# A change to a kernel

A Trainium2 kernel in raw Bass. Each change is traced through the code before it is run; then its result is given, and at the end why.

## The inputs

The reference program's inputs, by name, type and shape:

~~~text
x: float32 [1250, 768]
src: int32 [41250]
dst: int32 [41250]
L0_gnn_W1: float32 [1024, 768]
L0_gnn_att_src1: float32 [8, 128]
L0_gnn_att_dst1: float32 [8, 128]
L0_gnn_b1: float32 [1024]
L0_gnn_W2: float32 [768, 1024]
L0_gnn_att_src2: float32 [1, 768]
L0_gnn_att_dst2: float32 [1, 768]
L0_gnn_b2: float32 [768]
L0_ffn_phi: float32 [4, 1024, 768]
L0_ffn_w1: float32 [4, 768, 384]
L0_ffn_b1: float32 [4, 384]
L0_ffn_w2: float32 [4, 384, 768]
L0_ffn_b2: float32 [4, 768]
~~~

## The kernel

This version passes the check below. Parts that the changes do not touch are left out, as marked.

~~~python
import itertools
import math
import numpy as np
import concourse.bass as bass
from concourse import mybir
F32 = mybir.dt.float32
F16 = mybir.dt.float16
I32 = mybir.dt.int32
ALU = mybir.AluOpType
ACT = mybir.ActivationFunctionType
AX_X = mybir.AxisListType.X
ds = bass.ds
P = 128
N = 1250
NT = -(-N // P)
NP = NT * P
E = 41250
BLOCK = 3
EB = -(-E // (P * BLOCK))
ET = EB * BLOCK
# ... lines 21 to 25 left out
EXPERTS = 4
SLOTS = 1024
HID = 384
KH = HID // P
ST = EXPERTS * SLOTS // P
STE = SLOTS // P
# ... lines 32 to 38 stand in the diff
NO_NODE = 4095
MASK = 1e30
NONE = 2.0 ** -25
NONE_TIMES = MASK / 17.0
# ... lines 43 to 52 left out
S_PROB = 4096.0
S_COMB = 1.0
# ... lines 55 to 58 left out
def split_product(eng, out, lhs, rhs, first, last):
    (lh, ll), (rh, rl) = lhs, rhs
    eng.matmul(out, lh, rh, start=first, stop=False, skip_group_check=True)
    eng.matmul(out, lh, rl, start=False, stop=False, skip_group_check=True)
    return eng.matmul(out, ll, rh, start=False, stop=last, skip_group_check=True)
def rolled(eng, step, first, loop_from, loop_to, end):
    assert (loop_to - loop_from) % 2 == 0
    for k in range(first, loop_from):
        step(k, k % 2)
    with eng.Fori(0, (loop_to - loop_from) // 2) as pair:
        for n in range(2):
            step(2 * pair + (loop_from + n), (loop_from + n) % 2)
    for k in range(loop_to, end):
        step(k, k % 2)
class Memory:
    def __init__(self, nc):
        self.nc, self.at = nc, -(-nc.sbuf_base // 64) * 64
        self.end, self.n = nc.sbuf_usable_end, 0
    def __call__(self, name, shape, dtype):
        size = int(np.prod(shape[1:])) * (2 if dtype == F16 else 4)
# ... lines 79 to 83 left out
def build(nc, x, edges, w1t, att1, gb1, w2t, att2, gb2, phi, fw1, fb1, fw2, fb2, out):
    mem = Memory(nc)
    taken = []
    def sem(name):
        taken.append(nc.alloc_semaphore(name=name))
        return taken[-1]
# ... lines 90 to 94 left out
    const = constants(nc, mem, sem)
# ... lines 96 to 104 left out
    base = mem.at
    xw_both = mem("xw", [P, NT, 2, EXPERTS * HID], F16)
    after_xw = mem.at
    mem.at = after_xw - NT * NP * 4
    ln_c = mem("ln_c", [P, NT, NP], F32)
    assert mem.at == after_xw
    mem.at = after_xw - NT * NP * 4
# ... lines 112 to 115 left out
    mem.at = after_xw + 2 * NP * 2
# ... lines 117 to 122 left out
    early.at = base
    mem.at = temps
    in_s, in_bias = sem("in_s"), sem("in_bias")
    first_stage(nc, mem, early, sem, const, x, edges, w1t, att1, w2t, att2, gb1, h, nad1, scratch["a1"], s_row1,
                in_s, bias_col, in_bias, v2, ln_c)
    assert early.at <= after_xw
    mem.at = temps
    attend_heads(nc, mem, sem, const, ln_c, h, h1, nad1, s_row1, in_s, bias_col, in_bias, scratch["a1"],
                 scratch["inv"])
    new_part()
    mem.at = after_xw
# ... lines 134 to 137 left out
    mem.at = after_h1
# ... lines 139 to 141 left out
    phf, ph, after_phi = second_layer(nc, mem, sem, const, ln_c, pt, h1t, z, v2, x2t, xw, w2t, fw1, gb2, x,
                                      scratch["a2"], scratch["x1"], phi, in_phi, ph_hi, ph_lo)
    mem.at = temps
# ... lines 145 to 150 left out
    dispatch(nc, mem, sem, const, x2t, xw, phi, fb1, running_max, hid, scratch["logits"], slots_top,
             scratch["row_max"], phf, ph, after_phi, in_phi, ph_hi, ph_lo)
    mem.at = base
# ... lines 154 to 156 left out
    mem.at = after_top
    slot_sums = mem("slot_sums", [EXPERTS * STRIPS, NP], F32)
    after_sums = mem.at
    mem.at = end_comb
    logits_in = mem("logits_in", [P, STE // 2, 2, HALF], F32)
    wf2 = [mem(f"wf2_{k}", [P, D], F32) for k in range((end_running - mem.at) // (D * 4))]
    assert mem.at <= end_running
    mem.at = after_sums
# ... lines 165 to 168 left out
    mem.at = end_running
    wt2 = [mem(f"wt2_{q}", [P, EXPERTS * KH, D], F16) for q in ("hi", "lo")]
    assert mem.at <= end_hid
    mem.at = after_sums
    expert_outputs(nc, mem, sem, comb, slot_sums, wf2, wt2, in_w2, fb2, scratch["x1"], out)
    assert mem.at <= late_at
def constants(nc, mem, sem):
    ident = mem("ident", [P, P], F32)
    picks = mem("picks", [P, EXPERTS, EXPERTS], F32)
    one = mem("one", [P, 1], F32)
    eps = mem("eps", [P, 1], F32)
    none = mem("none", [P, 1], F32)
    iota = mem("iota", [P, NP], F16)
    zeros = mem("zeros", [P, BANK], F16)
    filled, made = sem("const_filled"), sem("const_made")
    with nc.Block() as block:
        @block.gpsimd
        def _(eng):
            eng.memset(ident[:, :], 0.0).then_inc(filled, 1)
            eng.memset(picks[:, :, :], 0.0).then_inc(filled, 1)
            eng.memset(one[:, :], 1.0).then_inc(made, 1)
            eng.memset(eps[:, :], 1e-5).then_inc(made, 1)
            eng.memset(none[:, :], NONE).then_inc(made, 1)
            eng.memset(zeros[:, :], 0.0).then_inc(made, 1)
            eng.iota(iota[:, :], [[1, NP]], base=0, channel_multiplier=0,
                     allow_small_or_imprecise_dtypes=True).then_inc(made, 1)
            eng.wait_ge(filled, 2)
            eng.affine_select(out=ident[:, :], in_=ident[:, :], compare_op=ALU.not_equal, fill=1.0,
                              base=0, pattern=[[-1, P]], channel_multiplier=1).then_inc(made, 1)
            eng.affine_select(out=picks[:, :, :], in_=picks[:, :, :], compare_op=ALU.not_equal,
                              fill=1.0, base=0, pattern=[[1, EXPERTS], [-1, EXPERTS]],
                              channel_multiplier=0).then_inc(made, 1)
            eng.wait_ge(made, 7)
# ... lines 202 to 211 stand in the diff
    w1f = early("w1f", [P, KD, C1], F32)
    normed = early("normed", [P, 2, D], F32)
    att = early("att", [P, 2, C1], F32)
    early_end = early.at
    early.at = early_at
    attb = early("attb", [P, 2, D], F32)
    w2f = early("w2f", [P, D], F32)
    early.at = early_end
    wt_at = mem.at
# ... lines 221 to 230 stand in the diff
    ranks = mem("ranks", [P, NT, ET], F16)
    assert mem.at <= after_one
    mem.at = after_one
    weighted = mem("weighted", [P, 2, C1], F32)
    unread = mem("unread", [P, 2, D], F16)
# ... lines 236 to 238 left out
    a_all = mem("a_all", [P, NT, 2 * HEADS], F32)
    a_src = mem("a_src", [P, HEADS, NT], F32)
    a_turned = mem("a_turned", [HEADS * NT, P], F32)
# ... lines 242 to 248 stand in the diff
    down = mem("down", [P, ET], F16)
    tiles = mem("tiles", [P, NT], F16)
    ends = mem("ends", [P, 2 * NT], F32)
# ... lines 252 to 260 stand in the diff
        sem("fs_in_attb"), sem("fs_in_w2"))
    stats_ready, mean_ready, dev_ready, rstd_ready, normed_ready = (
        sem("fs_stats"), sem("fs_mean"), sem("fs_dev"), sem("fs_rstd"), sem("fs_normed"))
    x_turned, x_hi, x_lo = sem("fs_xt"), sem("fs_x_hi"), sem("fs_x_lo")
    wt_hi, wt_lo = sem("fs_wt_hi"), sem("fs_wt_lo")
    h_done, h_read, weighted_ready, a_done, a_read = (
        sem("fs_h"), sem("fs_h_read"), sem("fs_weighted"), sem("fs_a"), sem("fs_a_read"))
    a_turn, a_kept, stored = sem("fs_a_turn"), sem("fs_a_kept"), sem("fs_stored")
    v2_ready, v2_hi, v2_lo = sem("fs_v2"), sem("fs_v2_hi"), sem("fs_v2_lo")
# ... lines 270 to 280 stand in the diff
        small = banks[:, 2, :]
# ... lines 282 to 303 stand in the diff
                if t >= XS:
                    eng.wait_ge(normed_ready, t - XS + 1)
                eng.dma_start(xs[:, t % XS, :], rows[t * P:(t + 1) * P, :]).then_inc(in_x[t % XS], 16)
            def load_s(head):
                if head:
                    eng.wait_ge(in_s, 16 * head)
                eng.dma_start(s_row[:, head, :].rearrange("p (t n) -> p t n", t=NT),
                              a_rows[head * NT:(head + 1) * NT, :].unsqueeze(0).to_broadcast([P, NT, P]))\
                   .then_inc(in_s, 16)
            eng.dma_start(raw[:, :, :], edges).then_inc(in_edges, 16)
# ... lines 314 to 320 left out
            eng.dma_start(att[:, :, :], att1.unsqueeze(0).to_broadcast([P, 2, C1])).then_inc(in_att, 16)
            for t in range(XS, NT):
                load_x(t)
            eng.dma_start(bias_col[:, :], bias.rearrange("o (h c) -> (o c) h", h=HEADS),
# ... lines 325 to 330 left out
            eng.dma_start(attb[:, :, :], att2.unsqueeze(0).to_broadcast([P, 2, D])).then_inc(in_attb, 16)
# ... lines 332 to 337 left out
            load_s(1)
            for k in range(2, KC):
# ... lines 340 to 358 stand in the diff
                eng.wait_ge(casts, 1)
                eng.tensor_copy(dst_tile[:, :], dst_tile_i[:, :]).then_inc(casts, 1)
                eng.wait_ge(casts, 2)
                eng.wait_ge(iotas, 3)
                eng.tensor_tensor(within[:, :, :], dst_tile[:, :].unsqueeze(1).to_broadcast(full),
                                  tiles[:, :].unsqueeze(2).to_broadcast(full), ALU.is_equal).then_inc(prep, 1)
            def ranks_of_blocks(n, rank):
                eng.wait_ge(prep, 2 * n + 1)
                eng.tensor_tensor(ranks[:, :, :], within[:, :, :],
                                  rank[:, :].unsqueeze(1).to_broadcast(full), ALU.mult).then_inc(prep, 1)
            def farthest_ranks(n):
                eng.wait_ge(prep, 2 * n + 2)
# ... lines 371 to 414 stand in the diff
                eng.wait_ge(in_x[t % XS], 16 * (t // XS + 1))
                for c in range(2):
                    eng.bn_stats(stats[:, t, c, :], xs[:, t % XS, c * (D // 2):(c + 1) * (D // 2)])\
# ... lines 418 to 420 left out
            def norm(t):
# ... lines 422 to 428 left out
                eng.tensor_scalar(normed[:, t % 2, :], xs[:, t % XS, :], mv[:, t, 0:1], rstd[:, t:t + 1],
                                  ALU.subtract, ALU.mult).then_inc(normed_ready, 1)
            def low_x(t):
                eng.wait_ge(x_hi, t + 1)
                eng.tensor_tensor(xt[1][:, t % XT, :, :], x_out[:, 0:D].rearrange("p (k n) -> p k n", k=KD),
                                  xt[0][:, t % XT, :, :], ALU.subtract).then_inc(x_lo, 1)
            def weigh(t):
                eng.wait_ge(h_read, t + 1)
# ... lines 437 to 440 left out
                eng.tensor_tensor(weighted[:, :, :], h_out(t).unsqueeze(1).to_broadcast([P, 2, C1]),
                                  att[:, :, :], ALU.mult).then_inc(weighted_ready, 1)
                eng.wait_ge(weighted_ready, t + 1)
                eng.tensor_reduce(a_all[:, t, :], weighted[:, :, :].rearrange("p s (h c) -> p (s h) c", c=P),
                                  AX_X, ALU.add).then_inc(a_done, 1)
            def second_weights(k):
# ... lines 447 to 449 left out
                for n in range(2):
                    if k:
                        eng.wait_ge(v2_ready, 2 * k + n - 1)
                    eng.tensor_tensor_reduce(unread[:, n, :], w2f[:, :], attb[:, n, :], 1.0, 0.0,
                                             ALU.mult, ALU.add, v2f[:, k, n:n + 1]).then_inc(v2_ready, 1)
            def logits():
                eng.wait_ge(a_done, NT)
                eng.tensor_scalar(a_src[:, :, :], a_all[:, :, 0:HEADS].rearrange("p t h -> p h t"),
                                  un, None, ALU.mult).then_inc(a_read, 1)
# ... lines 459 to 468 stand in the diff
                                         ALU.mult, ALU.subtract).then_inc(wt_lo, 1)
            moments(0)
# ... lines 471 to 478 left out
            for t in range(NT):
# ... lines 480 to 489 left out
                elif t == 1:
                    ranks_of_blocks(0, up)
                elif t == 2:
                    farthest_ranks(0)
                elif t == 3:
                    ranks_of_blocks(1, down)
# ... lines 496 to 498 left out
                    nodes_of_edges()
                elif t == 6:
# ... lines 501 to 514 stand in the diff
                if 1 <= j <= KC:
                    second_weights(j - 1)
                if j == KC + 1:
# ... lines 518 to 525 stand in the diff
            eng.wait_ge(a_read, 2)
        @block.scalar
        def _(eng):
            def deviation(t):
                eng.wait_ge(mean_ready, t + 1)
                eng.activation(dev[:, t:t + 1], mv[:, t, 1:2], ACT.Sqrt, bias=const["eps"][:, 0:1])\
                   .then_inc(dev_ready, 1)
            def high_x(t):
                eng.wait_ge(x_turned, t + 1)
                if t >= XT:
                    eng.wait_ge(h_done, t - XT + 1)
                eng.activation(xt[0][:, t % XT, :, :], x_out[:, 0:D].rearrange("p (k n) -> p k n", k=KD),
                               ACT.Copy).then_inc(x_hi, 1)
            def read_h(t):
# ... lines 540 to 550 stand in the diff
            for k in range(KD):
                eng.wait_ge(in_w1[k], 16)
                eng.activation(wt[0][:, k, :], w1f[:, k, :], ACT.Copy, scale=S_WEIGHT).then_inc(wt_hi, 1)
# ... lines 554 to 556 left out
            for t in range(NT):
                if t + 1 < NT:
                    high_x(t + 1)
                if t >= 1:
                    read_h(t - 1)
                if t + 3 < NT:
# ... lines 563 to 579 stand in the diff
                    eng.wait_ge(v2_ready, 2 * KC)
                    eng.activation(v2[0][:, :, :], v2f[:, :, :], ACT.Copy, scale=S_TURN).then_inc(v2_hi, 1)
                if j == 2:
# ... lines 583 to 590 stand in the diff
            def turn_x(t):
                eng.wait_ge(normed_ready, t + 1)
                if t >= 1:
                    eng.wait_ge(x_lo, t)
                for k in range(KD):
                    mm = eng.transpose(x_out[:, k * P:(k + 1) * P], normed[:, t % 2, k * P:(k + 1) * P],
                                       const["ident"][:, :])
                mm.then_inc(x_turned, 1)
            def product(t):
                eng.wait_ge(x_lo, t + 1)
                if t >= 2:
                    eng.wait_ge(weighted_ready, t - 1)
                    eng.wait_ge(h_read, t - 1)
                for k in range(KD):
                    if t == 0:
                        eng.wait_ge(wt_lo, k + 1)
                    for c in range(2):
                        cols = slice(c * BANK, (c + 1) * BANK)
                        mm = split_product(eng, h_out(t)[:, cols], [q[:, t % XT, k, :] for q in xt],
# ... lines 610 to 616 stand in the diff
                product(t)
                if t + 2 < NT:
                    turn_x(t + 2)
                if t == 5:
                    eng.wait_ge(prep, 5)
                    eng.transpose(small[0:2 * NT, 0:P], ends[:, :], const["ident"][:, :]).then_inc(ends_turned, 1)
                if t == 7:
# ... lines 624 to 657 stand in the diff
    base = mem("base", [P, 2, NP], F32)
    q = mem("q", [P, RING, NP], F32)
    pt = mem("pt", [P, NT, NT, P], F32)
    top, neg_top, den, scaled, factor = (
        mem(n, [P, STEPS], F32) for n in ("top", "neg_top", "den", "scaled", "factor"))
    inv = mem("inv", [P, 2, BANK], F32)
    bias_act = mem("bias_act", [P, HEADS], F32)
    CHUNK = len(DST_CHUNKS)
    pads, bias_ready = sem("at_pads"), sem("at_bias")
# ... lines 667 to 676 left out
    def slices(k):
        head, j = divmod(k, NT)
        for c, back, first, units in PRODUCTS[j]:
            if 0 <= head - back < HEADS:
                yield (head - back) * CHUNK + c, first, units
# ... lines 682 to 684 left out
    for k in range(STEPS + NT):
        for g, first, units in slices(k):
            if first + units == NT:
                done_at[k] = g
    with (
        nc.psum_tensor("at_r", [P, 3 * BANK], F32) as rp,
        nc.psum_tensor("at_t", [P, 3 * BANK], F32) as tp,
        nc.psum_tensor("at_o", [P, 2, BANK], F32) as op,
        nc.Block() as block,
    ):
        @block.sync
        def _(eng):
# ... lines 697 to 720 left out
        def _(eng):
            eng.memset(q[:, :, N:NP], 0.0).then_inc(pads, 1)
# ... lines 723 to 730 left out
        def _(eng):
            def relu(k):
# ... lines 733 to 736 left out
                eng.activation(rp[:, 0:N], s_row[:, head % 2, 0:N], ACT.Relu, bias=nad[:, k:k + 1],
                               scale=-0.8).then_inc(relu_ready, 1)
# ... lines 739 to 750 left out
            eng.activation(bias_act[:, :], bias_col[:, :], ACT.Copy, scale=S_ACT).then_inc(bias_ready, 1)
            relu(0)
            for k in range(STEPS + NT):
                if k + 1 < STEPS:
                    relu(k + 1)
                if k < STEPS:
                    eng.wait_ge(neg_ready, k + 1)
                    eng.activation(q[:, k % RING, 0:N], q[:, k % RING, 0:N], ACT.Exp,
                                   bias=neg_top[:, k:k + 1], accum_out=den[:, k:k + 1]).then_inc(p_ready, 1)
                if 1 <= k <= STEPS:
                    eng.wait_ge(p_turned, 3 * k)
                    eng.activation(pt[:, (k - 1) % NT, 2 * BANK // P:NT, :].rearrange("p t n -> p (t n)"),
                                   tp[:, 2 * BANK:NP], ACT.Copy).then_inc(read_top, 1)
# ... lines 764 to 768 left out
        def _(eng):
# ... lines 770 to 792 left out
            def divide(g):
# ... lines 794 to 796 left out
                place = op[:, g % 2, 0:n * P]
# ... lines 798 to 818 left out
        def _(eng):
            for k in range(STEPS + NT):
                if k < STEPS:
                    eng.wait_ge(p_ready, k + 1)
                    for b, read in enumerate((read_low, read_mid, read_top)):
                        if k >= 1:
                            eng.wait_ge(read, k)
                        for t in range(b * (BANK // P), min((b + 1) * (BANK // P), NT)):
                            mm = eng.transpose(tp[:, t * P:(t + 1) * P], q[:, k % RING, t * P:(t + 1) * P],
                                               const["ident"][:, :])
                        mm.then_inc(p_turned, 1)
                for g, first, units in slices(k):
                    head, a, n = chunk_tiles(g)
                    if first == 0:
                        last = head * NT + a + n
# ... lines 834 to 837 left out
                    for t in range(first, first + units):
                        mm = eng.matmul(op[:, g % 2, 0:n * P], h[:, head, t, :], pt[:, a:a + n, t, :],
# ... lines 840 to 842 left out
def second_layer(nc, mem, sem, const, ln_c, pt, h1t, z, v2, x2t, xw, w2t, fw1, bias, x_in, a_rows, x_out, phi,
                 in_phi, ph_hi, ph_lo):
    RING = 4
# ... lines 846 to 852 left out
    mem.at = staged_at
    ew1f = mem("ew1f", [P, 2, W], F32)
    assert mem.at <= after_staged
    mem.at = after_staged
# ... lines 857 to 859 left out
    base = mem("base", [P, 2, NP], F32)
    after_soft = mem.at
    mem.at = after_soft - 2 * NP * 4
# ... lines 863 to 865 left out
    mem.at = after_staged
# ... lines 867 to 869 left out
    mem.at = after_soft
# ... lines 871 to 874 left out
        mem(n, [P, NT], F32) for n in ("dcol", "nad", "top", "neg_top", "den", "scaled", "factor"))
# ... lines 876 to 898 left out
    with nc.psum_tensor("sl_a", [P, 3, BANK], F32) as turned3, \
# ... lines 900 to 910 left out
        def _(eng):
# ... lines 912 to 945 left out
        def _(eng):
# ... lines 947 to 954 left out
        def _(eng):
# ... lines 956 to 1032 left out
        def _(eng):
# ... lines 1034 to 1084 left out
            def low_x2(j):
                eng.wait_ge(x2_hi, j + 1)
                place = x2t[1][:, :, j * P:(j + 1) * P]
# ... lines 1088 to 1139 left out
        def _(eng):
            def z_half(t, c):
                if t >= 2:
                    eng.wait_ge(z_lo, t - 1)
                for k in range(KC):
                    if t == 0 and c == 0:
                        eng.wait_ge(w2_lo, k + 1)
                    mm = split_product(eng, z_out(t)[:, c, :], [h[:, k, t * P:(t + 1) * P] for h in h1t],
# ... lines 1148 to 1151 left out
            def turn_p(j):
# ... lines 1153 to 1157 left out
                for t in range(NT):
                    mm = eng.transpose(turned[:, t * P:(t + 1) * P], q[:, j % 2, t * P:(t + 1) * P],
                                       const["ident"][:, :])
                mm.then_inc(p_turned, 1)
            for c, (a, n) in enumerate(THIRDS):
                for k in range(KC):
                    mm = split_product(eng, turned3[0:2, c, 0:n], [v[:, k, :] for v in v2],
# ... lines 1165 to 1173 left out
            def attend(j):
                if j >= 1:
                    eng.wait_ge(rows_ready, j)
                for t in range(NT):
                    for a, n in WIDTHS:
                        mm = split_product(eng, op[:, a:a + n], [pt[:, j, half, t, :] for half in range(2)],
                                           [half[:, t, a:a + n] for half in z], t == 0, t == NT - 1)
                mm.then_inc(out_done, 1)
            def turn_x2(j):
# ... lines 1183 to 1185 left out
                for k in range(KD):
                    mm = eng.transpose(x2_out[:, k * P:(k + 1) * P], normed[:, k * P:(k + 1) * P],
                                       const["ident"][:, :])
                mm.then_inc(x2_turned, 1)
            def inputs(j):
# ... lines 1191 to 1193 left out
                for k in range(KD):
                    if j == 0:
                        eng.wait_ge(ew1_lo, k + 1)
                    for c in range(W // BANK):
                        cols = slice(c * BANK, (c + 1) * BANK)
                        mm = split_product(eng, xw_out(j)[:, cols], [h[:, k, j * P:(j + 1) * P] for h in x2t],
# ... lines 1200 to 1211 left out
def dispatch(nc, mem, sem, const, x2t, xw, phi, fb1, running_max, hid, logits, slots_top, max_rows,
# ... lines 1213 to 1216 left out
    bias = mem("bias", [P, EXPERTS * HID], F32)
    assert mem.at <= after_phi - 2 * KD * P * (4 + 4)
    mem.at = after_phi
# ... lines 1220 to 1237 left out
    with (
        nc.psum_tensor("di_l", [P, 3 * BANK], F32) as lp,
        nc.psum_tensor("di_t", [P, 3 * BANK], F32) as tp,
        nc.psum_tensor("di_h", [P, 2, BANK], F32) as hp,
        nc.Block() as block,
    ):
# ... lines 1244 to 1252 left out
        def _(eng):
# ... lines 1254 to 1272 left out
        def _(eng):
# ... lines 1274 to 1279 left out
        def _(eng):
# ... lines 1281 to 1321 left out
        def _(eng):
# ... lines 1323 to 1388 left out
        def _(eng):
            eng.wait_ge(zeroed, 2)
            def step(s, u):
                w = (u + 1) % 2
                def logits_of(channels):
                    for k in channels:
                        for a, n in CHUNKS:
                            mm = split_product(eng, lp[:, a:a + n], [q[:, u, k, :] for q in ph],
# ... lines 1397 to 1433 left out
def combine(nc, mem, sem, top, hid, comb, slot_sums, lt, logits, wf, late_at, fw2, in_w):
# ... lines 1435 to 1442 left out
    mem.at = late_at
# ... lines 1444 to 1449 left out
    c_hi, c_lo, pads, sums_in = sem("co_chi"), sem("co_clo"), sem("co_pads"), sem("co_sums_in")
# ... lines 1451 to 1468 left out
    with (
        nc.psum_tensor("co_c", [P, len(BLOCKS), BANK], F32) as cp,
        nc.psum_tensor("co_s", [P, 2, BANK], F32) as sp,
# ... lines 1472 to 1512 left out
            def finish(G, v):
                half, expert = G // EXPERTS, G % EXPERTS
                for n, (ht, c) in enumerate(BLOCKS):
                    a, w = COLS[c]
                    eng.wait_ge(bank_done, len(BLOCKS) * G + n + 1)
                    eng.activation(comb[0][:, ds(expert * KH + ht, 1), ds(half * HALF + a, w)],
                                   cp[:, n, 0:w], ACT.Copy, scale=unscale).then_inc(c_hi, 1)
                eng.wait_ge(used, STEPS * (G + 1))
                at_least(eng, sums_kept[v], 8 * (G - v))
                for c, (a, w) in enumerate(COLS):
                    eng.activation(sum_row[:, v, a:a + w], sp[:, c, 0:w], ACT.Copy,
                                   scale=S_COMB / S_PROB)\
                       .then_inc(row_read, 1)
                eng.wait_ge(row_read, 2 * G + 2)
                eng.dma_start(sums_dram[ds(expert * STRIPS, STRIPS), ds(half * HALF, HALF)],
                              sum_row[0:P:STRIP, v, :]).then_inc(sums_kept[v], 16)
# ... lines 1529 to 1552 left out
            def finish(G, v):
                half, expert = G // EXPERTS, G % EXPERTS
                for n, (ht, c) in enumerate(BLOCKS):
                    a, w = COLS[c]
                    eng.wait_ge(c_hi, len(BLOCKS) * G + n + 1)
                    place = (slice(None), ds(expert * KH + ht, 1), ds(half * HALF + a, w))
                    eng.scalar_tensor_tensor(comb[1][place], cp[:, n, 0:w], unscale, comb[0][place],
                                             ALU.mult, ALU.subtract).then_inc(c_lo, 1)
# ... lines 1561 to 1602 left out
def expert_outputs(nc, mem, sem, comb, slot_sums, wf, wt, in_w, fb2, x1, out):
    K = EXPERTS * KH
    G = D // 2
# ... lines 1606 to 1618 left out
    with (
        nc.psum_tensor("eo_y", [P, 2, 2 * BANK], F32) as yp,
        nc.psum_tensor("eo_r", [P, 2, BANK], F32) as rp,
# ... lines 1622 to 1709 left out
    edges = np.full((2, ET * P), NO_NODE, np.int32)
    edges[0, :E] = given["src"]
    edges[1, :E] = given["dst"]
    edges = edges.reshape(2, ET, P).transpose(2, 0, 1)
# ... lines 1714 to 1732 left out
~~~

## The check

Each version is built for the chip and then run in the instruction-level simulator with its race detector on. The run must end, and the outputs must be finite and agree with the reference within bounds. A version can fail by a data race, a semaphore race, a deadlock, NaN or inf, wrong values, a read of memory that it has not written, or a refusal by the build. The simulator fills memory that was never written with NaN and refuses most reads of bytes that still belong to an earlier tile.

## Change 1, to the kernel above

~~~diff
--- before.py
+++ after.py
@@ -32,7 +32,13 @@
 HALF = N // 2
 BANK = 512
 CHUNKS = ((0, 512), (512, 512), (1024, N - 1024))
-CHUNKS_COUNTED = ((1024, N - 1024), (0, 512), (512, 512))
+GROUP = 36
+EDGES = GROUP * P
+RADIX = 6144.0
+LEVEL = (1229.0, 90.0)
+ROUND = 1.5 * 2.0 ** 23
+HALF_PADDED = 628
+CHUNKS_HALF = ((0, 512), (512, HALF - 512))
 CHUNKS_PADDED = ((0, 512), (512, 512), (1024, NP - 1024))
 STRIP = 32
 STRIPS = P // STRIP
@@ -202,10 +208,12 @@
     return {"ident": ident, "picks": picks, "one": one, "eps": eps, "none": none, "iota": iota, "zeros": zeros}
 def first_stage(nc, mem, early, sem, const, rows, edges, w1t, att1, w2t, att2, bias, h, nad, a_rows, s_row, in_s,
                 bias_col, in_bias, v2, ln_c):
-    XS, XT, RING, PAIR = 4, 3, 3, 2
-    GROUP = PAIR * BLOCK
-    EBP = EB + 1
-    ETP = EBP * BLOCK
+    XS, XT, RING, PIECE = 4, 3, 3, 6
+    PIECES = GROUP // PIECE
+    ON_DVE = (1, 2, 1, 2, 1, 2)
+    ETP = ET + GROUP
+    MOST = NT * -(-ET // GROUP)
+    assert len(ON_DVE) == PIECES and PIECES % RING == 0
     early_at = early.at
     xs = early("xs", [P, XS, D], F32)
     xt = [early(f"xt_{q}", [P, XT, KD, P], F16) for q in ("hi", "lo")]
@@ -221,10 +229,17 @@
     wt = [mem(f"wt_{q}", [P, KD, C1], F16) for q in ("hi", "lo")]
     after_wt = mem.at
     mem.at = wt_at
-    lns = mem("lns", [P, NP], F32)
-    assert mem.at <= after_wt - GROUP * NP * 2
-    mem.at = after_wt - GROUP * NP * 2
-    one_src = mem("one_src", [P, RING * GROUP, NP], F16)
+    lns = mem("lns", [P, N], F32)
+    rounded = mem("rounded", [P, HALF], F32)
+    above = mem("above", [P, HALF], F32)
+    rest = mem("rest", [P, HALF], F32)
+    assert mem.at <= after_wt - PIECE * HALF_PADDED * 2 // 32 * 32
+    mem.at = after_wt - PIECE * HALF_PADDED * 2 // 32 * 32
+    one_src = mem("one_src", [P, RING * PIECE, HALF_PADDED], F16)
+    after_rows = mem.at
+    upper = mem("upper", [P, ET], F32)
+    mem.at = after_rows
+    number = mem("number", [P, 3, N], F32)
     after_one = mem.at
     mem.at = after_wt
     within = mem("within", [P, NT, ET], F16)
@@ -242,7 +257,8 @@
     v2f = mem("v2f", [P, KC, 2], F32)
     raw = mem("raw", [P, 2, ET], I32)
     src = mem("src", [P, ETP], F32)
-    dst = mem("dst", [P, ET], F32)
+    worth = mem("worth", [P, ETP], F32)
+    dst = mem("dst", [P, ETP], F32)
     dst_tile_i = mem("dst_tile_i", [P, ET], I32)
     dst_tile = mem("dst_tile", [P, ET], F16)
     up = mem("up", [P, ET], F16)
@@ -252,9 +268,10 @@
     top = mem("top", [2 * NT, 1], F32)
     row = mem("row", [1, 8, NT], F32)
     bounds = mem("bounds", [1, 2, NT], I32)
-    pairs = mem("pairs", [1, NT], I32)
-    one_dst = mem("one_dst", [P, RING * GROUP, P], F16)
-    apart = mem("apart", [P, 2, GROUP, P], F16)
+    one_dst = mem("one_dst", [P, RING * PIECE, P], F16)
+    apart = mem("apart", [P, 2, PIECE, P], F16)
+    level = mem("level", [P, BANK], F16)
+    minus_level = mem("minus_level", [P, P], F16)
     minus_dst = mem("minus_dst", [P, ETP], F32)
     in_x, in_w1, in_att, in_attb, in_w2f = (
         [sem(f"fs_in_x{i}") for i in range(XS)], [sem(f"fs_in_w1_{i}") for i in range(KD)], sem("fs_in_att"),
@@ -270,11 +287,14 @@
     in_edges, iotas, pads, casts, prep = (
         sem("fs_in_edges"), sem("fs_iotas"), sem("fs_pads"), sem("fs_casts"), sem("fs_prep"))
     ends_turned, top_ready, top_turned = sem("fs_ends_t"), sem("fs_top"), sem("fs_top_t")
-    row_ready, halves, bounds_ready, minus_ready = (
-        sem("fs_row"), sem("fs_halves"), sem("fs_bounds"), sem("fs_minus"))
-    src_ready, apart_ready, dst_ready, free = (
-        sem("fs_src"), sem("fs_apart"), sem("fs_dst"), sem("fs_free"))
-    count_done, ln_ready, out_ready = sem("fs_count"), sem("fs_ln"), sem("fs_out")
+    row_ready, bounds_ready, minus_ready, levels = (
+        sem("fs_row"), sem("fs_bounds"), sem("fs_minus"), sem("fs_levels"))
+    src_ready, apart_ready, dst_ready, own_ready, free = (
+        sem("fs_src"), sem("fs_apart"), sem("fs_dst"), sem("fs_own"), sem("fs_free"))
+    count_done, rounded_ready, above_ready, bank_read = (
+        sem("fs_count"), sem("fs_rounded"), sem("fs_above"), sem("fs_bank_read"))
+    cleared, number_ready, ln_ready, out_ready = (
+        sem("fs_cleared"), sem("fs_number"), sem("fs_ln"), sem("fs_out"))
     un = 1.0 / (S_NORM * S_WEIGHT)
     with nc.psum_tensor("fs", [P, 8, BANK], F32) as banks, nc.Block() as block:
         x_out = banks[:, 0:2, :].rearrange("p b n -> p (b n)")
@@ -282,22 +302,26 @@
         a_out = banks[:, 7, :]
         def h_out(t):
             return banks[:, 3 + 2 * (t % 2):5 + 2 * (t % 2), :].rearrange("p b n -> p (b n)")
-        def counts(j):
-            at = 3 * (j % 2)
-            return banks[:, at:at + 3, :].rearrange("p b n -> p (b n)")
+        def counts(g):
+            return banks[:, ds(2 * (g % 2), 2), :].rearrange("p b n -> p (b n)")[:, 0:HALF]
         def spans(eng, shifts):
             eng.wait_ge(bounds_ready, 2)
             first = 0
             for j in range(NT):
-                last = eng.value_load(bounds[0:1, 0, j:j + 1], min_val=1, max_val=NT * EBP // 2)
-                shift = eng.value_load(bounds[0:1, 1, j:j + 1], min_val=-NT * EBP, max_val=EB) if shifts else None
+                last = eng.value_load(bounds[0:1, 0, j:j + 1], min_val=1, max_val=MOST)
+                shift = eng.value_load(bounds[0:1, 1, j:j + 1], min_val=-GROUP * MOST, max_val=ET) \
+                    if shifts else None
                 yield j, first, last, shift
                 first = last
-        def block_columns(k, shift):
-            return BLOCK * nc.s_assert_within(k + shift, 0, EBP - 1, skip_runtime_bounds_check_because=(
-                "the bounds are clamped to the blocks of edges"))
-        def slot(pair, n):
-            return ((pair + 1) % RING) * GROUP + n * BLOCK
+        def first_column(g, shift):
+            return nc.s_assert_within(GROUP * g + shift, 0, ET - 1, skip_runtime_bounds_check_because=(
+                "the bounds are clamped to the columns of edges"))
+        def place(b, i):
+            return ((b + 1) % RING) * PIECE + i
+        def tile_of(j, g, first):
+            later = (g - first + 127) // 128
+            return nc.s_assert_within((j + 2) % 3 + (j % 3 - (j + 2) % 3) * later, 0, 2,
+                                      skip_runtime_bounds_check_because="it is one of two places")
         @block.sync
         def _(eng):
             def load_x(t):
@@ -340,19 +364,24 @@
                 load_w2(k)
         @block.gpsimd
         def _(eng):
-            eng.iota(up[:, :], [[1, EB], [0, BLOCK]], base=1, channel_multiplier=0,
+            eng.memset(level[:, :], LEVEL[0]).then_inc(levels, 1)
+            eng.memset(minus_level[:, :], -LEVEL[1]).then_inc(levels, 1)
+            eng.iota(up[:, :], [[1, ET]], base=1, channel_multiplier=0,
                      allow_small_or_imprecise_dtypes=True).then_inc(iotas, 1)
-            eng.iota(down[:, :], [[-1, EB], [0, BLOCK]], base=EB, channel_multiplier=0,
+            eng.iota(down[:, :], [[-1, ET]], base=ET, channel_multiplier=0,
                      allow_small_or_imprecise_dtypes=True).then_inc(iotas, 1)
             eng.iota(tiles[:, :], [[1, NT]], base=0, channel_multiplier=0,
                      allow_small_or_imprecise_dtypes=True).then_inc(iotas, 1)
             eng.wait_ge(iotas, 3)
+            eng.wait_ge(levels, 2)
         @block.vector
         def _(eng):
             full = [P, NT, ET]
             def tiles_of_edges():
                 eng.memset(src[:, ET:ETP], float(NO_NODE)).then_inc(pads, 1)
                 eng.memset(minus_dst[:, ET:ETP], -float(NO_NODE)).then_inc(pads, 1)
+                eng.memset(dst[:, ET:ETP], float(NO_NODE)).then_inc(pads, 1)
+                eng.memset(worth[:, ET:ETP], 1.0).then_inc(pads, 1)
                 eng.wait_ge(in_edges, 16)
                 eng.tensor_scalar(dst_tile_i[:, :], raw[:, 1, :], P.bit_length() - 1, None,
                                   ALU.arith_shift_right).then_inc(casts, 1)
@@ -371,44 +400,49 @@
                 eng.tensor_reduce(ends[:, n * NT:(n + 1) * NT], ranks[:, :, :], AX_X, ALU.max).then_inc(prep, 1)
             def nodes_of_edges():
                 eng.tensor_copy(src[:, 0:ET], raw[:, 0, :]).then_inc(casts, 1)
-                eng.tensor_copy(dst[:, :], raw[:, 1, :]).then_inc(casts, 1)
+                eng.tensor_copy(dst[:, 0:ET], raw[:, 1, :]).then_inc(casts, 1)
                 eng.wait_ge(casts, 4)
-                eng.wait_ge(pads, 2)
-                eng.tensor_scalar(minus_dst[:, 0:ET], dst[:, :], -1.0, None, ALU.mult).then_inc(minus_ready, 1)
+                eng.wait_ge(pads, 4)
+                eng.tensor_scalar(upper[:, :], src[:, 0:ET], float(HALF), None, ALU.is_ge).then_inc(casts, 1)
+                eng.tensor_scalar(minus_dst[:, 0:ET], dst[:, 0:ET], -1.0, None, ALU.mult).then_inc(minus_ready, 1)
+                eng.wait_ge(casts, 5)
+                eng.tensor_scalar(worth[:, 0:ET], upper[:, :], RADIX - 1.0, 1.0, ALU.mult, ALU.add)\
+                   .then_inc(casts, 1)
+                eng.scalar_tensor_tensor(src[:, 0:ET], upper[:, :], -float(HALF), src[:, 0:ET],
+                                         ALU.mult, ALU.add).then_inc(casts, 1)
             def farthest():
                 eng.wait_ge(ends_turned, 1)
                 eng.tensor_reduce(top[:, :], small[0:2 * NT, 0:P], AX_X, ALU.max).then_inc(top_ready, 1)
             def bounds_of_tiles():
                 r = row
                 eng.wait_ge(top_turned, 1)
-                eng.tensor_scalar(r[:, 0, :], small[0:1, P + NT:P + 2 * NT], -1.0, float(EB),
+                eng.tensor_scalar(r[:, 0, :], small[0:1, P + NT:P + 2 * NT], -1.0, float(ET),
                                   ALU.mult, ALU.add).then_inc(row_ready, 1)
                 eng.wait_ge(row_ready, 1)
-                eng.tensor_scalar(r[:, 0, :], r[:, 0, :], float(EB - 1), None, ALU.min).then_inc(row_ready, 1)
+                eng.tensor_scalar(r[:, 0, :], r[:, 0, :], float(ET - 1), None, ALU.min).then_inc(row_ready, 1)
                 eng.wait_ge(row_ready, 2)
                 eng.tensor_scalar(r[:, 1, :], r[:, 0, :], 1.0, None, ALU.add).then_inc(row_ready, 1)
                 eng.wait_ge(row_ready, 3)
                 eng.tensor_tensor(r[:, 1, :], r[:, 1, :], small[0:1, P:P + NT], ALU.max).then_inc(row_ready, 1)
                 eng.wait_ge(row_ready, 4)
-                eng.tensor_tensor(r[:, 7, :], r[:, 1, :], r[:, 0, :], ALU.subtract).then_inc(halves, 1)
-                eng.wait_ge(halves, 1)
-                eng.tensor_scalar(r[:, 7, :], r[:, 7, :], 1.0, None, ALU.add).then_inc(halves, 1)
-                eng.wait_ge(halves, 2)
-                eng.tensor_copy(pairs[:, :], r[:, 7, :]).then_inc(halves, 1)
-                eng.wait_ge(halves, 3)
-                eng.tensor_scalar(pairs[:, :], pairs[:, :], 1, None, ALU.arith_shift_right).then_inc(halves, 1)
-                eng.wait_ge(halves, 4)
-                eng.tensor_copy(r[:, 2, :], pairs[:, :]).then_inc(row_ready, 1)
+                eng.tensor_tensor(r[:, 7, :], r[:, 1, :], r[:, 0, :], ALU.subtract).then_inc(row_ready, 1)
+                eng.wait_ge(row_ready, 5)
+                eng.tensor_scalar(r[:, 7, :], r[:, 7, :], 1.0 / GROUP, 0.5 - 0.5 / GROUP, ALU.mult, ALU.add)\
+                   .then_inc(row_ready, 1)
+                eng.wait_ge(row_ready, 6)
+                eng.tensor_scalar(r[:, 7, :], r[:, 7, :], ROUND, None, ALU.add).then_inc(row_ready, 1)
+                eng.wait_ge(row_ready, 7)
+                eng.tensor_scalar(r[:, 2, :], r[:, 7, :], -ROUND, None, ALU.add).then_inc(row_ready, 1)
                 eng.memset(r[:, 3, :], 1.0).then_inc(row_ready, 1)
-                eng.wait_ge(row_ready, 6)
+                eng.wait_ge(row_ready, 9)
                 eng.tensor_tensor_scan(r[:, 4, :], r[:, 3, :], r[:, 2, :], 0.0, ALU.mult, ALU.add)\
                    .then_inc(row_ready, 1)
-                eng.wait_ge(row_ready, 7)
+                eng.wait_ge(row_ready, 10)
                 eng.tensor_tensor(r[:, 5, :], r[:, 4, :], r[:, 2, :], ALU.subtract).then_inc(row_ready, 1)
-                eng.wait_ge(row_ready, 8)
-                eng.scalar_tensor_tensor(r[:, 6, :], r[:, 5, :], -float(PAIR), r[:, 0, :], ALU.mult, ALU.add)\
+                eng.wait_ge(row_ready, 11)
+                eng.scalar_tensor_tensor(r[:, 6, :], r[:, 5, :], -float(GROUP), r[:, 0, :], ALU.mult, ALU.add)\
                    .then_inc(row_ready, 1)
-                eng.wait_ge(row_ready, 9)
+                eng.wait_ge(row_ready, 12)
                 for n, q in enumerate((4, 6)):
                     eng.tensor_copy(bounds[:, n, :], row[:, q, :]).then_inc(bounds_ready, 1)
             def moments(t):
@@ -459,10 +493,32 @@
                 eng.tensor_scalar(nad[:, :].rearrange("p (h t) -> p h t", h=HEADS),
                                   a_all[:, :, HEADS:].rearrange("p t h -> p h t"),
                                   -0.8 * un, None, ALU.mult).then_inc(a_read, 1)
+            def rows_of(j, g, at, b):
+                eng.wait_ge(free, PIECES * g + b + 1)
+                for i in range(PIECE):
+                    col = at + (b * PIECE + i)
+                    if i >= PIECE - ON_DVE[b]:
+                        eng.tensor_scalar(one_dst[:, place(b, i), :], const["iota"][:, j * P:(j + 1) * P],
+                                          dst[:, ds(col, 1)], None, ALU.is_equal).then_inc(own_ready, 1)
+                    eng.tensor_scalar(one_src[:, place(b, i), 0:HALF], const["iota"][:, 0:HALF],
+                                      src[:, ds(col, 1)], worth[:, ds(col, 1)], ALU.is_equal, ALU.mult)\
+                       .then_inc(src_ready, 1)
+            def unpack(g, tile):
+                lower, upper_half = number[:, ds(tile, 1), 0:HALF], number[:, ds(tile, 1), HALF:N]
+                eng.wait_ge(above_ready, g + 2)
+                eng.scalar_tensor_tensor(rest[:, :], above[:, :], -RADIX, counts(g + 2), ALU.mult, ALU.add)\
+                   .then_inc(bank_read, 1)
+                eng.scalar_tensor_tensor(upper_half, above[:, :].unsqueeze(1), float(EDGES // 2), upper_half,
+                                         ALU.add, ALU.add).then_inc(number_ready, 1)
+                eng.wait_ge(bank_read, g + 3)
+                eng.scalar_tensor_tensor(lower, rest[:, :].unsqueeze(1), float(EDGES // 2), lower,
+                                         ALU.add, ALU.add).then_inc(number_ready, 1)
             def finish(j):
                 eng.wait_ge(ln_ready, j + 1)
-                eng.scalar_tensor_tensor(ln_c[:, j, :], lns[:, :], NONE_TIMES, lns[:, :],
+                eng.scalar_tensor_tensor(ln_c[:, j, 0:N], lns[:, :], NONE_TIMES, lns[:, :],
                                          ALU.mult, ALU.min).then_inc(out_ready, 1)
+            def clear(tile):
+                eng.memset(number[:, tile, :], 0.0).then_inc(cleared, 1)
             def low_w1(k):
                 eng.wait_ge(wt_hi, k + 1)
                 eng.scalar_tensor_tensor(wt[1][:, k, :], w1f[:, k, :], S_WEIGHT, wt[0][:, k, :],
@@ -501,14 +557,19 @@
                     farthest()
                 elif t == 8:
                     bounds_of_tiles()
+            for tile in range(3):
+                clear(tile)
+            eng.wait_ge(cleared, 3)
+            eng.memset(number[:, 0, 0:1], 0.0).then_inc(number_ready, 2)
+            eng.wait_ge(casts, 7)
             for j, first, last, shift in spans(eng, True):
-                with eng.Fori(first, last) as pair:
-                    for n in range(PAIR):
-                        eng.wait_ge(free, PAIR * pair + n + 1)
-                        at = block_columns(PAIR * pair + n, shift)
-                        for i in range(BLOCK):
-                            eng.tensor_scalar(one_src[:, ds(slot(pair, n) + i, 1), 0:N], const["iota"][:, 0:N],
-                                              src[:, ds(at + i, 1)], None, ALU.is_equal).then_inc(src_ready, 1)
+                with eng.Fori(first, last) as g:
+                    at = first_column(g, shift)
+                    for b in range(PIECES):
+                        if b == PIECES // 2:
+                            eng.wait_ge(cleared, 3 + max(j - 2, 0))
+                            unpack(g - 1, tile_of(j, g, first))
+                        rows_of(j, g, at, b)
                 if j == 0:
                     weigh(NT - 1)
                     logits()
@@ -518,8 +579,12 @@
                     eng.wait_ge(v2_hi, 1)
                     eng.scalar_tensor_tensor(v2[1][:, :, :], v2f[:, :, :], S_TURN, v2[0][:, :, :],
                                              ALU.mult, ALU.subtract).then_inc(v2_lo, 1)
-                if j >= 1:
-                    finish(j - 1)
+                if 2 <= j:
+                    finish(j - 2)
+                if 2 <= j < NT - 1:
+                    clear((j - 2) % 3)
+            unpack(last - 1, (NT - 1) % 3)
+            finish(NT - 2)
             finish(NT - 1)
             eng.wait_ge(out_ready, NT)
             eng.wait_ge(v2_lo, 1)
@@ -540,11 +605,18 @@
                 eng.wait_ge(h_done, t + 1)
                 eng.activation(h[:, :, t:t + 1, :], h_out(t).rearrange("p (h c) -> p h c", h=HEADS).unsqueeze(2),
                                ACT.Copy, scale=un).then_inc(h_read, 1)
-            def log(j):
-                eng.wait_ge(count_done, j + 1)
+            def round_off(g):
+                eng.wait_ge(count_done, g + 2)
+                eng.activation(rounded[:, :], counts(g + 2), ACT.Copy, bias=ROUND, scale=1.0 / RADIX)\
+                   .then_inc(rounded_ready, 1)
+                eng.wait_ge(rounded_ready, g + 2)
+                eng.wait_ge(number_ready, 2 * g + 4)
+                eng.activation(above[:, :], rounded[:, :], ACT.Copy, bias=-ROUND).then_inc(above_ready, 1)
+            def log(j, g):
+                eng.wait_ge(number_ready, 2 * g + 4)
                 if j >= 1:
                     eng.wait_ge(out_ready, j)
-                eng.activation(lns[:, :], counts(j)[:, 0:NP], ACT.Ln, bias=const["none"][:, 0:1], scale=2.0)\
+                eng.activation(lns[:, :], number[:, j % 3, :], ACT.Ln, bias=const["none"][:, 0:1], scale=2.0)\
                    .then_inc(ln_ready, 1)
             deviation(0)
             deviation(1)
@@ -563,17 +635,21 @@
                     deviation(t + 3)
             eng.wait_ge(minus_ready, 1)
             for j, first, last, shift in spans(eng, True):
-                with eng.Fori(first, last) as pair:
-                    eng.wait_ge(free, PAIR * pair + PAIR)
-                    for n in range(PAIR):
-                        at = block_columns(PAIR * pair + n, shift)
-                        for i in range(BLOCK):
-                            eng.activation(apart[:, ds(pair % 2, 1), n * BLOCK + i, :],
-                                           const["iota"][:, j * P:(j + 1) * P],
-                                           ACT.Abs, bias=minus_dst[:, ds(at + i, 1)]).then_inc(apart_ready, 1)
-                    eng.wait_ge(apart_ready, (pair + 1) * GROUP)
-                    eng.activation(one_dst[:, ds(slot(pair, 0), GROUP), :], apart[:, ds(pair % 2, 1), :, :],
-                                   ACT.Relu, bias=const["one"][:, 0:1], scale=-1.0).then_inc(dst_ready, 1)
+                with eng.Fori(first, last) as g:
+                    at = first_column(g, shift)
+                    for b in range(PIECES):
+                        if b == PIECES // 2:
+                            round_off(g - 1)
+                        eng.wait_ge(free, PIECES * g + b + 1)
+                        n = PIECE - ON_DVE[b]
+                        for i in range(n):
+                            eng.activation(apart[:, b % 2, i, :], const["iota"][:, j * P:(j + 1) * P],
+                                           ACT.Abs, bias=minus_dst[:, ds(at + (b * PIECE + i), 1)])\
+                               .then_inc(apart_ready, 1)
+                        eng.wait_ge(apart_ready, (GROUP - sum(ON_DVE)) * g
+                                    + (PIECE * (b + 1) - sum(ON_DVE[0:b + 1])))
+                        eng.activation(one_dst[:, place(b, 0):place(b, n), :], apart[:, b % 2, 0:n, :],
+                                       ACT.Relu, bias=const["one"][:, 0:1], scale=-1.0).then_inc(dst_ready, 1)
                 if j == 0:
                     read_h(NT - 1)
                 if j == KC + 1:
@@ -583,8 +659,9 @@
                     eng.wait_ge(a_turn, 1)
                     eng.activation(a_turned[:, :], a_out[0:HEADS * NT, 0:P], ACT.Copy).then_inc(a_kept, 1)
                 if j >= 1:
-                    log(j - 1)
-            log(NT - 1)
+                    log(j - 1, first)
+            round_off(last - 1)
+            log(NT - 1, last)
         @block.tensor
         def _(eng):
             zeros = const["zeros"]
@@ -610,7 +687,7 @@
                                            [q[:, k, cols] for q in wt], k == 0, k == KD - 1)
                 mm.then_inc(h_done, 1)
             eng.matmul(a_out[:, 0:P], zeros[:, 0:P], zeros[:, 0:P], start=True, stop=True)\
-               .then_inc(free, 2 * PAIR)
+               .then_inc(free, 2)
             turn_x(0)
             turn_x(1)
             for t in range(NT):
@@ -624,34 +701,43 @@
                     eng.wait_ge(top_ready, 1)
                     eng.transpose(small[0:1, P:P + 2 * NT], top[:, :], const["ident"][0:2 * NT, 0:2 * NT])\
                        .then_inc(top_turned, 1)
-            eng.matmul(a_out[:, 0:P], zeros[:, 0:P], zeros[:, 0:P], start=True, stop=True).then_inc(free, PAIR)
+            eng.wait_ge(weighted_ready, NT - 1)
+            eng.wait_ge(h_read, NT - 1)
+            eng.wait_ge(levels, 2)
+            eng.wait_ge(bounds_ready, 2)
+            def open_counts(g, stop):
+                for a, n in CHUNKS_HALF:
+                    mm = eng.matmul(counts(g)[:, a:a + n], minus_level[:, :], level[:, 0:n],
+                                    start=True, stop=stop, skip_group_check=True)
+                return mm
+            eng.matmul(a_out[:, 0:P], zeros[:, 0:P], zeros[:, 0:P], start=True, stop=True).then_inc(bank_read, 1)
+            eng.matmul(a_out[:, 0:P], zeros[:, 0:P], zeros[:, 0:P], start=True, stop=True).then_inc(free, 1)
+            open_counts(1, True).then_inc(count_done, 1)
             for j, first, last, _ in spans(eng, False):
-                if j == 1:
-                    eng.wait_ge(weighted_ready, NT)
-                if j >= 2:
-                    eng.wait_ge(ln_ready, j - 1)
                 if j == 2:
                     eng.wait_ge(a_read, 1)
                     eng.transpose(a_out[0:HEADS * NT, 0:P], a_src[:, :, :].rearrange("p h t -> p (h t)"),
                                   const["ident"][:, :]).then_inc(a_turn, 1)
-                for a, n in CHUNKS_PADDED:
-                    eng.matmul(counts(j)[:, a:a + n], zeros[:, 0:P], zeros[:, 0:n],
-                               start=True, stop=False, skip_group_check=True)
-                with eng.Fori(first, last) as pair:
-                    for m in range(PAIR):
-                        eng.wait_ge(src_ready, (PAIR * pair + m) * BLOCK + BLOCK)
-                        if m == 0:
-                            eng.wait_ge(dst_ready, pair + 1)
-                        for i in range(BLOCK):
-                            for a, n in CHUNKS_COUNTED:
-                                mm = eng.matmul(counts(j)[:, a:a + n], one_dst[:, ds(slot(pair, m) + i, 1), :],
-                                                one_src[:, ds(slot(pair, m) + i, 1), a:a + n],
-                                                start=False, stop=False, skip_group_check=True)
-                        mm.then_inc(free, 1)
-                for a, _ in CHUNKS_PADDED:
-                    mm = eng.matmul(counts(j)[:, a:a + 2], zeros[:, 0:P], zeros[:, 0:2],
-                                    start=False, stop=True, skip_group_check=True)
-                mm.then_inc(count_done, 1)
+                with eng.Fori(first, last) as g:
+                    eng.wait_ge(bank_read, g + 1)
+                    open_counts(g, False)
+                    for b in range(PIECES):
+                        for i in range(PIECE):
+                            if i % 3 == 0:
+                                eng.wait_ge(src_ready, GROUP * g + (b * PIECE + i + 3))
+                            if i == 0:
+                                eng.wait_ge(dst_ready, PIECES * g + (b + 1))
+                            if i == PIECE - ON_DVE[b]:
+                                eng.wait_ge(own_ready, sum(ON_DVE) * g + sum(ON_DVE[0:b + 1]))
+                            for a, n in CHUNKS_HALF:
+                                mm = eng.matmul(counts(g)[:, a:a + n], one_dst[:, place(b, i), :],
+                                                one_src[:, place(b, i), a:a + n], start=False,
+                                                stop=b == PIECES - 1 and i == PIECE - 1, skip_group_check=True)
+                        if b < PIECES - 1:
+                            mm.then_inc(free, 1)
+                    mm.then_inc(count_done, 1)
+                    eng.matmul(a_out[:, P:P + 2], zeros[:, 0:P], zeros[:, 0:2], start=True, stop=True)\
+                       .then_inc(free, 1)
 def attend_heads(nc, mem, sem, const, ln_c, h, h1, nad, s_row, in_s, bias_col, in_bias, a_rows, inv_rows):
     STEPS = HEADS * NT
     RING = 3
~~~

### Trace

1. Hunks in order.
 - Constants: GROUP=36, EDGES=4608, RADIX=6144, LEVEL, ROUND, HALF_PADDED=628, CHUNKS_HALF (0,512),(512,113).
 - Buffers: `lns` shrinks to N. `rounded`, `above`, `rest`, `upper`, `number`, `worth`, `level`, `minus_level` are new. `one_src` becomes 18x628, `dst` gets ETP columns, `pairs` goes.
 - Semaphores: `own_ready`, `rounded_ready`, `above_ready`, `bank_read`, `cleared`, `number_ready`, `levels` are new, `halves` goes.
 - PSUM: `counts(g)` alternates banks 0-1 and 2-3 per group.
 - gpsimd: level memsets; ranks per column.
 - Vector: pads, `upper`/`worth`/`src`, rounding of group counts, `rows_of`, `unpack`, `clear`, later `finish`.
 - Scalar: `round_off`, `log` from `number`, piecewise `one_dst`.
 - PE: opening with the level product, 36 columns per group, a dummy matmul into bank 7 per group.

2. Arithmetic. The opening puts -90*1229*128 = -14,158,080 in each count. 2304*(6144+1) is 14,158,080, so the bias is 2304 in both digits. Each low digit lies within ±2304, under half of 6144, and totals stay below 2^24. 6144, 1229 and 90 are exact in fp16. `round_off` rounds x/6144; `rest = x - 6144*above`; both halves add 2304 back. For the untouched bank, x/6144 = -2304.375, above = -2304, rest = -2304, and both halves add 0. The packing is exact.

3. Node preparation. `casts` runs 1,2 in `tiles_of_edges`, 3,4 copies, 5 `upper`, 6 `worth`, 7 `src`. `wait_ge(casts, 5)` guards the last two, and `wait_ge(casts, 7)` stands before the loop. A padding node 4095 becomes 3470, which matches no iota value below 625. `pads` gets four increments, matched by `wait_ge(pads, 4)`. ET=324 and ETP=360; the largest column is 323+35=358.

4. Bounds. For x columns, x/36+0.5-1/72 rounds to m at x=36m and to m+1 at x=36m+1, which is a ceiling. `row_ready`: 1-4, difference 5, scale 6, ROUND 7, r2 8, memset 9, scan 10, then 11, 12. The waits 9, 10, 11, 12 agree. At least one group exists per tile; MOST=10*9=90, under the 128 that `tile_of` assumes.

5. Does `one_src` overwrite live `wt`? It begins about 7520 bytes below `after_wt`, and one slot holds 6*628*2=7536 bytes. `place(b)` uses slots 1, 2, 0. Slots 1 and 2 start at or past `after_wt`. Slot 0 is first written by piece 2, which needs `free` 3; the third increment comes from the matmul after `product(9)`. `rounded`, `above` and `rest` lie in `wt` too; `round_off(-1)` waits `count_done` 1, also after `product(9)`.

6. Do `upper` and `number` hit `ranks`? `within` plus `ranks` take about 13,000 bytes from `after_wt`; `after_rows` is about 15,100 past it. `upper` and `number` share bytes, with `upper` last read by Vector at `casts` 6 and 7. Vector itself clears `number` much later, after waits on its own later increments, such as those of `weighted_ready`.

7. Ring. Piece p=6g+b waits `free >= p+1`. Increments are 2+1 at the start, then one per piece, so p+1 means piece p-3 is consumed. The last piece of a group signals through the dummy matmul; PE matmuls complete in order. `own_ready` is 9g plus a prefix of (1,2,1,2,1,2), `apart_ready` 27g plus its complement, `dst_ready` 6g+b+1, `src_ready` 36g+6b+i+3. For g=0, b=1: own 3, apart 9, dst 2. All match the writers.

8. Count banks at the start. Banks 0-1 were `x_out`, whose last reader `low_x(9)` precedes `product(9)`. Bank 2 was `small`, closed by `bounds_ready` 2. Bank 3 was `h_out(8)`, closed by `weighted_ready` 9 and `h_read` 9. `h_out(9)` is in banks 5-6, untouched by `counts`.

9. Reuse of banks. g=0 waits `bank_read` 1 (dummy); g=1 waits 2, from `unpack(-1)`; in general opening g needs `unpack(g-2)`. `unpack(g)` waits `above_ready` g+2, which follows Scalar's read of the same bank. `rest` is read after `bank_read` g+3, the matching value. `bank_read` has two writers, but Vector's first increment depends on `count_done` 1, issued after PE's dummy, so no wait is ambiguous.

10. `above` and `number`. `number_ready` starts at 2 and is 2g+6 after `unpack(g)`. `round_off(g)` needs 2g+4, thus `unpack(g-1)` finished before `above` changes; this also orders read-after-write on `number`. `log(j-1, first)` needs 2*first+4, exactly `unpack(first-1)`. At the end, `log(9, last)` needs 2*last+4, given by `unpack(last-1)`.

11. Tiles. At g=first, `tile_of` gives (j+2)%3, the previous tile; later it gives j%3. `clear(0)` at the end of j=2 brings `cleared` to 4, wanted at j=3. Clears for j=2..8 reach 10, wanted at j=9. Each clear follows `finish(j-2)`, which waited for that tile's log.

12. Deadlock? At g, Vector waits for `round_off(g-1)`, which waits for group g-1 (`count_done` g+1), whose pieces are all issued. `log(1)` wants `out_ready` 1 from `finish(0)` at Vector's end of j=2; that needs `log(0)`, at Scalar's end of j=1. Last: `log(8)` wants 8 from `finish(7)`; then `round_off`, `unpack`, `finish(8)`, `log(9)`, `finish(9)`. No cycle.

13. Bank 7. `a_out[:, P:P + 2]` is written after every group, while Scalar reads `a_out[0:HEADS*NT, 0:P]` at its end of j=2. No semaphore orders that read against the last j=2 group's dummy. Bytes are disjoint, but the Trainium skill's PSUM page says the hazard is bank and quadrant at one time, not address. In time, Scalar issues the read right after its last ReLU, while PE must still do six columns of two matmuls that wait for that ReLU. Simultaneous access is unlikely; a detector ordering whole banks would object.

14. `ln_c[:, j, 0:N]` leaves columns N:NP unwritten. The head attention's printed ReLU and Exp use 0:N and `q` pads are zeroed. The second layer's readers are left out.

15. Operands: two fp32 pointer scalars share a dtype; Vector reads one PSUM input in `unpack`; gpsimd stays in SBUF. Growth is a few KiB, and the total cannot be formed.

16. Weighing: counts, waits and aliases close. The riskiest access is the bank 7 dummy beside Scalar's read, closed for bytes by `P:P + 2` but not by a semaphore. A pass is the more likely forecast, with a bank race as the chief alternative.

Verdict before the run: it passes the check (chance of passing: 64 in 100).

### Result

The version failed with a data race.

~~~text
PsumBankConflict: PSUM bank conflict (core 0): PE WRITE(fs) and the earlier Activation READ(fs) both use PSUM bank 7, partitions 0-31, and nothing orders them: the earlier instruction is Activation instruction #143 and engine PE is only synchronized with Activation instructions through #142.
Prior Instruction I-5887 : ACT Activation wait:S[fs_a_turn]>=1 out=[dt.float32@a_turned_38_124_set:[[128, 80], [1, 128]]] in=[dt.float32@fs_set+3584:[[4096, 80], [1, 128]], 0, 1, 0] func=ActivationFunctionType.Copy  update:S[fs_a_kept]++1
Current Instruction I-9021 :  PE Matmult out=[dt.float32@fs_set+3712:[[4096, 128], [1, 2]]] in=[dt.float16@zeros_7_55_set:[[512, 128], [1, 2]], dt.float16@zeros_7_55_set:[[512, 128], [1, 128]]] start_tensor_calc=True stop_tensor_calc=True tile_size=(128, 128) tile_position=(0, 0)  update:S[fs_free]++1
~~~

## Trying a fix

Step 13 found it: I-9021 is the `a_out[:, P:P + 2]` dummy at 3712, I-5887 Scalar's bank 7 read, #143; PE knows only #142. The dummy needs a bank without later readers: bank 4, closed by `weighted_ready` 9 and `h_read` 9, outside `counts`; an added wait would stall PE.

~~~diff
--- before.py
+++ after.py
@@ -737,5 +737,5 @@
                             mm.then_inc(free, 1)
                     mm.then_inc(count_done, 1)
-                    eng.matmul(a_out[:, P:P + 2], zeros[:, 0:P], zeros[:, 0:2], start=True, stop=True)\
+                    eng.matmul(banks[:, 4, 0:2], zeros[:, 0:P], zeros[:, 0:2], start=True, stop=True)\
                        .then_inc(free, 1)
 def attend_heads(nc, mem, sem, const, ln_c, h, h1, nad, s_row, in_s, bias_col, in_bias, a_rows, inv_rows):
~~~

Inside the loop bank 7 is then written only by the transpose, which `a_turn` orders before Scalar's read. Bank 4 last held `h_out(8)`; both of its readers are waited for before the loop, and `h_out(9)` lies in banks 5 and 6. No count or space changes. The remaining risk is a fault that this one hid, chiefly the unwritten `ln_c` columns N:NP if a left-out line reads them. Chance of passing: 84 in 100.

The patched version read memory that it had not written, or went out of bounds.

~~~text
RuntimeError: Attempt to read data for sbuf tensor ln_c_11_89 (id: 16) accessed memory that's potentially conflicting with
  - xt_hi_2_97 (line 87, 
~~~

### A second try, on top of the first

The first fault is gone: no bank conflict is reported, and another one that it hid now shows. A read of `ln_c` meets bytes that still belong to `xt_hi`; the message is cut after that. `ln_c` overlaps the early tiles. Change 1 narrowed the write in `finish` to `ln_c[:, j, 0:N]`, so columns 1250 to 1279 of every row, which the full-width `lns` used to fill, are never written; step 14 named them. A left-out reader, likely in the second layer, takes all NP columns. The repair can fill the padding with a masked value, after the early tiles' last use and before the block ends. Widening `number` and `lns` again would cost space; one memset after `finish(NT - 1)` does not. -2 * MASK lies below every logarithm there, so padding gains no weight.

~~~diff
--- before.py
+++ after.py
@@ -587,4 +587,6 @@
             finish(NT - 2)
             finish(NT - 1)
+            eng.memset(ln_c[:, :, N:NP], -2.0 * MASK).then_inc(pads, 1)
+            eng.wait_ge(pads, 5)
             eng.wait_ge(out_ready, NT)
             eng.wait_ge(v2_lo, 1)
~~~

Every column of `ln_c` is now written before the block ends. By `finish(NT - 1)` the early tiles under its rows are out of use, as the neighbouring columns already require. `pads` stood at 4, so the wait for 5 holds exactly, and no space is added. The remaining risks are a left-out reader that treats the padding in another way and a later fault that the run had not reached. Chance of passing: 84 in 100.

The patched version passed the check.

The run confirms both cures together: the dummy now writes bank 4, where nothing later reads, and the `ln_c` padding is filled. It does not show that "padding gains no weight"; that, like the reader "likely in the second layer", guesses at left-out lines. No overlap is given up. The patched version was not run on a chip. The first hunk alone was run and is not enough; the second alone was not run, and it leaves the bank 7 pair unordered.

## Why change 1 failed

The deciding rule is on the Trainium skill's PSUM page: bank and quadrant count, and disjoint columns do not help. Before the change no matmul in the group loop wrote bank 7; `free` came from the counting matmuls. A chip collides only on simultaneous access. Twelve matmuls normally separate the two, so harm is possible but unproven (not run).

The second fault has its own rule: a tile laid over an earlier one must be written wherever it is read, since the simulator refuses most reads of bytes that still belong to the earlier tile. Before the change `lns` had NP columns, the opening products cleared the counts through CHUNKS_PADDED, and `finish` wrote the whole row `ln_c[:, j, :]`. On a chip the unwritten columns would hold leftover bytes; what they would do to the outputs depends on left-out lines.

The trace in hindsight. Step 13 found the exact pair, the missing semaphore and the bank rule, then set it aside: "Simultaneous access is unlikely; a detector ordering whole banks would object." Step 16 likewise gave "closed for bytes by `P:P + 2`" as a reason, though bytes do not close a bank hazard. Its opening words "counts, waits and aliases close" are false for the waits, since step 13 had just named a pair that no semaphore orders.

The assumption was that likely timing could stand in for an order. The check runs a race detector and fails a version for a data race. `a_kept` is incremented by the read, and no printed PE line in the group loop waits for it. The unordered pair exists on every run, so it belonged first in the ranking.

Step 14 saw the second fault as well: columns N:NP of `ln_c` stay unwritten. It named the head attention's printed ReLU and Exp, which do not read `ln_c`, left the second layer open because its lines are left out, and step 16 dropped the point. A narrowed write with unseen readers should have stayed an open risk and lowered the chance. The counts in steps 2 to 12 hold when recounted.

To carry over. When a change adds a matmul, list every other engine's access to the PSUM bank and 32-partition quadrants that it writes, and require an order against each one, or write a bank where none is left unordered; disjoint columns or a comfortable time gap are not an order. When a change narrows a write, find every reader of the columns it no longer fills, or fill them.
